# Reordered products in the half-matrix projection for the output layer, and later timing of the reciprocal-denominator statistic in attention

A Trainium2 kernel in Tile, reviewed for correctness before it was run.

## The reference

~~~python
import numpy as np
import jax
import jax.numpy as jnp
def _softmax(x, axis=-1):
    return jax.nn.softmax(x, axis=axis)
def _gelu(x):
    return jax.nn.gelu(x, approximate=True)
def _silu(x):
    return jax.nn.silu(x)
def _sigmoid(x):
    return jax.nn.sigmoid(x)
def _layernorm(x, axis=-1, eps=1e-5):
    m = jnp.mean(x, axis=axis, keepdims=True)
    v = jnp.var(x, axis=axis, keepdims=True)
    return (x - m) / jnp.sqrt(v + eps)
def _scatter_add(tgt, idx, src, axis=0):
    return tgt.at[idx].add(src)
def _segment_sum(src, seg, n):
    return jax.ops.segment_sum(src, seg, n)
kernel_name = 'mk_adj_preln_d2_adj_512_3d8471'
def setup_inputs(seed: int = 0):
    np.random.seed(seed)
    _w = jnp.asarray
    def _rec_inputs():
        import jax
        import jax.numpy as jnp
        _gk = jax.random.key(seed)
        x = -0.0003929 + 0.9999 * jax.random.normal(jax.random.fold_in(_gk, 1), (64, 256, 512), jnp.float32)
        _a = jax.random.bernoulli(jax.random.fold_in(_gk, 2), 0.0625, (256, 256))
        _a = jnp.logical_or(_a, jnp.swapaxes(_a, -1, -2))
        _a = jnp.logical_or(_a, jnp.eye(256, dtype=bool))
        _af = _a.astype(jnp.float32)
        _af = _af * jax.random.uniform(jax.random.fold_in(_gk, 3), (256, 256), jnp.float32, 0.05, 1)
        adj = _af
        return x, adj
    x, adj = _rec_inputs()
    def _L0_gnn_setup():
        import jax, jax.numpy as jnp
        import numpy as np
        B, N, D, O = (8, 4096, 512, 512)
        key = jax.random.key(seed)
        k1, k2, k3, k4 = jax.random.split(key, 4)
        x = jax.random.normal(k1, (B, N, D), dtype=jnp.float32)
        adj = jax.random.uniform(k2, (N, N), dtype=jnp.float32)
        weight = jax.random.normal(k3, (D, O), dtype=jnp.float32) * 0.02
        bias = jax.random.normal(k4, (O,), dtype=jnp.float32) * 0.02
        return {'x': x, 'adj': adj, 'weight': weight, 'bias': bias}
    _L0_gnn_all = _L0_gnn_setup()
    _L0_gnn_in = {k: v for k, v in _L0_gnn_all.items() if k in ('weight', 'bias', )}
    del _L0_gnn_all
    def _L1_gnn_setup():
        import jax, jax.numpy as jnp
        import numpy as np
        B, N, D, H = (4, 2048, 512, 8)
        HD = D // H
        key = jax.random.key(seed)
        ks = jax.random.split(key, 10)
        x = jax.random.normal(ks[0], (B, N, D), dtype=jnp.float32)
        adj = (jax.random.uniform(ks[1], (N, N)) < 0.1).astype(jnp.float32)
        s = 1.0 / np.sqrt(D)
        Wq = jax.random.normal(ks[2], (D, D), dtype=jnp.float32) * s
        Wk = jax.random.normal(ks[3], (D, D), dtype=jnp.float32) * s
        Wv = jax.random.normal(ks[4], (D, D), dtype=jnp.float32) * s
        Wo = jax.random.normal(ks[5], (D, D), dtype=jnp.float32) * s
        bq = jnp.zeros((D,), jnp.float32)
        bk = jnp.zeros((D,), jnp.float32)
        bv = jnp.zeros((D,), jnp.float32)
        bo = jnp.zeros((D,), jnp.float32)
        return {'x': x, 'adj': adj, 'Wq': Wq, 'bq': bq, 'Wk': Wk, 'bk': bk, 'Wv': Wv, 'bv': bv, 'Wo': Wo, 'bo': bo}
    _L1_gnn_all = _L1_gnn_setup()
    _L1_gnn_in = {k: v for k, v in _L1_gnn_all.items() if k in ('Wq', 'bq', 'Wk', 'bk', 'Wv', 'bv', 'Wo', 'bo', )}
    del _L1_gnn_all
    return {
        "x": x,
        "adj": adj,
        "L0_gnn_weight": _L0_gnn_in["weight"],
        "L0_gnn_bias": _L0_gnn_in["bias"],
        "L1_gnn_Wq": _L1_gnn_in["Wq"],
        "L1_gnn_bq": _L1_gnn_in["bq"],
        "L1_gnn_Wk": _L1_gnn_in["Wk"],
        "L1_gnn_bk": _L1_gnn_in["bk"],
        "L1_gnn_Wv": _L1_gnn_in["Wv"],
        "L1_gnn_bv": _L1_gnn_in["bv"],
        "L1_gnn_Wo": _L1_gnn_in["Wo"],
        "L1_gnn_bo": _L1_gnn_in["bo"],
    }
def reference(x, adj, L0_gnn_weight, L0_gnn_bias, L1_gnn_Wq, L1_gnn_bq, L1_gnn_Wk, L1_gnn_bk, L1_gnn_Wv, L1_gnn_bv, L1_gnn_Wo, L1_gnn_bo):
    import jax
    import jax.numpy as jnp
    def _L0_gnn_ref(x, adj, weight, bias):
        import jax, jax.numpy as jnp
        import numpy as np
        B, N, D, O = (8, 4096, 512, 512)
        y = jnp.einsum('nm,bmd->bnd', adj, x)
        out = jnp.einsum('bnd,do->bno', y, weight) + bias
        return out
    def _L1_gnn_ref(x, adj, Wq, bq, Wk, bk, Wv, bv, Wo, bo):
        import jax, jax.numpy as jnp
        import numpy as np
        B, N, D, H = (4, 2048, 512, 8)
        HD = D // H
        b, n, d = x.shape
        q = (x @ Wq + bq).reshape(b, n, H, HD)
        k = (x @ Wk + bk).reshape(b, n, H, HD)
        v = (x @ Wv + bv).reshape(b, n, H, HD)
        scores = jnp.einsum('bqhd,bkhd->bhqk', q, k) / jnp.sqrt(jnp.float32(HD))
        scores = scores + (1.0 - adj)[None, None, :, :] * -1000000000.0
        attn = jax.nn.softmax(scores, axis=-1)
        out = jnp.einsum('bhqk,bkhd->bqhd', attn, v).reshape(b, n, d)
        return out @ Wo + bo
    h = jnp.maximum(_layernorm(x, axis=-1), 0.0)
    x = x + _L0_gnn_ref(h, adj, L0_gnn_weight, L0_gnn_bias)
    h = jnp.maximum(_layernorm(x, axis=-1), 0.0)
    x = x + _L1_gnn_ref(h, adj, L1_gnn_Wq, L1_gnn_bq, L1_gnn_Wk, L1_gnn_bk, L1_gnn_Wv, L1_gnn_bv, L1_gnn_Wo, L1_gnn_bo)
    return x
~~~

## The kernel before

This version passed the check below.

Parts that the change does not touch are left out, as marked.

~~~python
from contextlib import ExitStack
import concourse.bass as bass
import concourse.tile as tile
from concourse import mybir
from concourse.masks import make_identity
from concourse._compat import with_exitstack
F32 = mybir.dt.float32
I32 = mybir.dt.int32
AF = mybir.ActivationFunctionType
ALU = mybir.AluOpType
AX = mybir.AxisListType
P = 128
EPS = 1e-5
SCALE = 1.0 / 8.0
MASKED = -1000000000.0
BOUND = 1.0e22
def load_weight(nc, pool, w, name):
    t = pool.tile([P, w.shape[0] // P, w.shape[1]], F32, name=name)
    nc.sync.dma_start(t, w.rearrange("(c p) o -> p c o", p=P))
    return t
def load_row(queue, pool, b, name):
    t = pool.tile([P, b.shape[0]], F32, name=name)
    queue.dma_start(t, bass.AP(tensor=b.tensor, offset=b.offset, ap=[[0, P], [1, b.shape[0]]]))
    return t
def load_column(nc, pool, b, name):
    t = pool.tile([P, b.shape[0] // P], F32, name=name)
    nc.sync.dma_start(t, b.rearrange("(c p) -> p c", p=P))
    return t
def moments(nc, pool, mv, t, src, name):
    st = pool.tile([P, nc.vector.BN_STATS_DIM], F32, tag="st", name=f"st_{name}_{t}")
    nc.vector.bn_stats(st, src)
    nc.vector.bn_aggr(mv[:, t, :], st)
def norm_scales(nc, pool, mhalf, mv, name):
    n = mv.shape[1]
    rs = pool.tile([P, n], F32, tag="rs", name=f"rs_{name}")
    nb = pool.tile([P, n], F32, tag="nb", name=f"nb_{name}")
# ... lines 37 to 41 left out
def general_path(tc, x, adj, w0, b0, wq, bq, wk, bk, wv, bv, wo, bo, out):
    nc = tc.nc
    B, N, D = x.shape
    H, HD = 8, D // 8
    DC, NT, HP = D // P, N // P, H // 2
    with ExitStack() as ctx:
        const = ctx.enter_context(tc.tile_pool(name="g_const", bufs=1))
        act = ctx.enter_context(tc.tile_pool(name="g_act", bufs=1))
        att = ctx.enter_context(tc.tile_pool(name="g_att", bufs=2))
        small = ctx.enter_context(tc.tile_pool(name="g_small", bufs=2))
        psum = ctx.enter_context(tc.tile_pool(name="g_psum", bufs=1, space=bass.MemoryType.PSUM))
        adj_sb = const.tile([P, NT, N], F32, name="g_adj")
# ... lines 54 to 64 left out
        ident = const.tile([P, P], F32, name="g_ident")
        make_identity(nc, ident)
        mhalf = const.tile([P, NT], F32, name="g_mhalf")
        nc.vector.memset(mhalf, -0.5)
        adjT = const.tile([P, NT, N], F32, name="g_adjT")
        pa = psum.tile([P, NT, N], F32, tag="mm", name="g_pa", bufs=2)
# ... lines 71 to 74 left out
        mask = const.tile([P, NT, N], F32, name="g_mask")
# ... lines 76 to 78 left out
        def body(i):
            xt = act.tile([P, NT, D], F32, name="g_xt")
            nc.sync.dma_start(xt, x[bass.ds(i, 1)].rearrange("b (t p) d -> p (b t) d", p=P))
            mv = small.tile([P, NT, 2], F32, name="g_mv0")
# ... lines 83 to 85 left out
            h = act.tile([P, NT, D], F32, name="g_h")
# ... lines 87 to 89 left out
            yT = act.tile([P, DC, N], F32, name="g_yT")
            for d in range(DC):
                ps = psum.tile([P, N], F32, tag="mm", name=f"g_py{d}", bufs=2)
# ... lines 93 to 96 left out
            x1 = act.tile([P, NT, D], F32, name="g_x1")
            mv = small.tile([P, NT, 2], F32, name="g_mv1")
            for t in range(NT):
                ps = psum.tile([P, D], F32, tag="mm", name=f"g_pw{t}", bufs=2)
# ... lines 101 to 106 left out
            h1T = act.tile([P, DC, N], F32, name="g_h1T")
            for t in range(NT):
                h1 = act.tile([P, D], F32, name="g_h1")
                nc.scalar.activation(h1, x1[:, t, :], AF.Relu, bias=nb[:, t:t + 1], scale=rs[:, t:t + 1])
                ps = psum.tile([P, DC, P], F32, tag="mm", name=f"g_ph{t}", bufs=2)
# ... lines 112 to 116 left out
            for w, bias, n in ((wq_sb, bq_c, "q"), (wk_sb, bk_c, "k")):
                o = act.tile([P, HP, N], F32, name=f"g_{n}T")
                for m in range(HP):
                    ps = psum.tile([P, N], F32, tag="mm", name=f"g_p{n}{m}", bufs=2)
                    for d in range(DC):
                        nc.tensor.matmul(ps, w[:, d, m * P:(m + 1) * P], h1T[:, d, :],
                                         start=(d == 0), stop=(d == DC - 1))
                    nc.scalar.activation(o[:, m, :], ps, AF.Identity, bias=bias[:, m:m + 1])
                qk.append(o)
            v = act.tile([P, NT, D], F32, name="g_v")
            for t in range(NT):
                ps = psum.tile([P, D], F32, tag="mm", name=f"g_pv{t}", bufs=2)
# ... lines 129 to 132 left out
            oT = act.tile([P, HP, N], F32, name="g_oT")
            for hp in range(HP):
                ps = psum.tile([P, 2, NT * N], F32, tag="sc", name=f"g_sc{hp}")
                for t in range(NT):
                    for j in range(2):
                        nc.tensor.matmul(ps[:, j, t * N:(t + 1) * N],
                                         qk[0][j * HD:(j + 1) * HD, hp, t * P:(t + 1) * P],
                                         qk[1][j * HD:(j + 1) * HD, hp, :], start=True, stop=True)
                a = att.tile([P, 2 * NT, N], F32, tag="a", name=f"g_a{hp}")
                nc.vector.scalar_tensor_tensor(a.rearrange("p (j t) m -> p j (t m)", j=2), ps, SCALE, mask_b,
                                               op0=ALU.mult, op1=ALU.add)
                nmax = small.tile([P, 2 * NT], F32, name="g_nmax")
                nc.vector.tensor_reduce(nmax, a, AX.X, ALU.max, negate=True)
                den = small.tile([P, 2 * NT], F32, name="g_den")
                for i4 in range(2 * NT):
                    nc.scalar.activation(a[:, i4, :], a[:, i4, :], AF.Exp, bias=nmax[:, i4:i4 + 1],
                                         accum_out=den[:, i4:i4 + 1])
                rden = small.tile([P, 2 * NT], F32, name="g_rden")
                nc.vector.reciprocal(rden, den)
                for i4 in range(2 * NT):
                    nc.gpsimd.tensor_scalar(a[:, i4, :], a[:, i4, :], rden[:, i4:i4 + 1], None, op0=ALU.mult)
                po = psum.tile([P, N], F32, tag="po", name=f"g_po{hp}")
                aT = att.tile([P, 2, NT, N], F32, tag="aT", name=f"g_aT{hp}")
                for j in range(2):
                    ps = psum.tile([P, NT, N], F32, tag="mm", name=f"g_tr{hp}{j}", bufs=2)
# ... lines 158 to 166 left out
            for t in range(NT):
                ps = psum.tile([P, D], F32, tag="mm", name=f"g_pp{t}", bufs=2)
# ... lines 169 to 192 left out
):
    nc = tc.nc
    B, N, D = x.shape
    H, HD = 8, D // 8
    DC = D // P
    NT = N // P
    GB = 2
    T = GB * NT
    GN = GB * N
    NG = B // GB
    HQ = 2
    HF = D // 2
    assert (N, D, HD, GN) == (256, 512, 64, 512)
    keep = ctx.enter_context(tc.tile_pool(name="keep", bufs=1))
    stats = keep.tile([P, 2, NG * HQ], F32, name="stats")
    flag = keep.tile([1, 1], I32, name="flag")
    main = ExitStack()
    const = main.enter_context(tc.tile_pool(name="const", bufs=1))
    dram = main.enter_context(tc.tile_pool(name="between", bufs=1, space=bass.MemoryType.DRAM))
    xpool = main.enter_context(tc.tile_pool(name="x", bufs=4))
    act = main.enter_context(tc.tile_pool(name="act", bufs=1))
    tmp = main.enter_context(tc.tile_pool(name="tmp", bufs=3))
    small = main.enter_context(tc.tile_pool(name="small", bufs=4))
    psum = main.enter_context(tc.tile_pool(name="psum", bufs=1, space=bass.MemoryType.PSUM))
    main.enter_context(tc.manual_schedule())
    free_banks, bank_of = list(range(8)), {}
    def bank(shape, name):
        i = free_banks.pop(0)
        t = psum.tile(shape, F32, tag=f"bank{i}", name=name)
        bank_of[id(t)] = (i, t)
        return t
    def give(t):
        free_banks.append(bank_of.pop(id(t))[0])
    clock, later, entered = [0], [], [0]
    def after(delay, fn, *args):
        entered[0] += 1
        later.append((clock[0] + delay, entered[0], fn, args))
    def tick():
        clock[0] += 1
        due = sorted((e for e in later if e[0] <= clock[0]), key=lambda e: e[:2])
        later[:] = [e for e in later if e[0] > clock[0]]
        for _, _, fn, args in due:
            fn(*args)
    X, H0, Q, K, V, OT = {}, {}, {}, {}, {}, {}
    NI = P // 32
# ... lines 238 to 241 left out
    def load(g):
        X[g] = xpool.tile([P, T, D], F32, tag="x", name=f"x_{g}")
# ... lines 244 to 248 left out
    X1 = [dram.tile([GB, N, D], F32, name=f"residual_{g}") for g in range(NG)]
    HT = [dram.tile([P, DC, NI, GB, N // NI], F32, name=f"hidden_{g}") for g in range(NG)]
    load(0)
    adj_r = tmp.tile([P, NT, N], F32, tag="u", name="adj_r")
# ... lines 253 to 256 left out
    ident = const.tile([P, P], F32, name="ident")
    make_identity(nc, ident)
    mhalf = const.tile([P, T], F32, name="mhalf")
    nc.vector.memset(mhalf, -0.5)
    ones = const.tile([P, HD], F32, name="ones")
    nc.vector.memset(ones, 1.0)
    adjT = const.tile([P, NT, N], F32, name="adjT")
    def turn_adjacency():
        adj_p = tmp.tile([P, NT, N], F32, tag="u", name="adj_p")
# ... lines 266 to 273 left out
        nc.vector.tensor_copy(adjT, pa)
        give(pa)
    maskT = const.tile([P, NT, N], F32, name="maskT")
    maskT_f = maskT.rearrange("p k n -> p (k n)")
    top = const.tile([P, N], F32, name="top")
    top_b = top[:, None, :].to_broadcast([P, 2 * NT, N])
    def masks():
        adj_sb = tmp.tile([P, NT, N], F32, tag="u", name="adj_sb")
        nc.sync.dma_start(adj_sb, adj.rearrange("(t p) m -> p t m", p=P))
        yield
        pm = bank([P, NT, N], "pm")
        for k in range(NT):
            for t in range(NT):
                nc.tensor.transpose(pm[:, k, t * P:(t + 1) * P], adj_sb[:, t, k * P:(k + 1) * P], ident)
        nc.vector.tensor_scalar(maskT, pm, -1.0, 1.0, op0=ALU.mult, op1=ALU.add)
        give(pm)
        yield
        nc.vector.tensor_scalar(maskT, maskT, MASKED, None, op0=ALU.mult)
        yield
        nc.vector.tensor_scalar(adj_sb, adj_sb, -1.0, 1.0, op0=ALU.mult, op1=ALU.add)
        yield
        nc.vector.tensor_scalar(adj_sb, adj_sb, MASKED, None, op0=ALU.mult)
        yield
        rowmax = small.tile([P, NT], F32, tag="rowmax", name="rowmax", bufs=1)
        nc.vector.tensor_reduce(rowmax, adj_sb, AX.X, ALU.max)
        spread = tmp.tile([P, NT, P], F32, tag="u", name="spread")
        nc.vector.tensor_copy(spread, rowmax[:, :, None].to_broadcast([P, NT, P]))
        yield
        pt = bank([P, N], "pt")
        for t in range(NT):
            nc.tensor.transpose(pt[:, t * P:(t + 1) * P], spread[:, t, :], ident)
        nc.vector.tensor_copy(top, pt)
        give(pt)
    L1 = {}
    def load_layer1(n):
# ... lines 309 to 313 left out
        else:
            bv_c = const.tile([P, DC], F32, name="bv_c")
            wo_sb = const.tile([P, DC, D], F32, name="wo_sb")
# ... lines 317 to 323 left out
    def out_bias():
        wo_sb, bo_r, bv_c = L1["o"]
        bvb = tmp.tile([P, DC, P], F32, tag="u", name="bvb")
        nc.vector.tensor_copy(bvb, bv_c[:, :, None].to_broadcast([P, DC, P]))
        yield
        ps = bank([P, D], "pbo")
        for d in range(DC):
            nc.tensor.matmul(ps, bvb[:, d, :], wo_sb[:, d, :], start=(d == 0), stop=(d == DC - 1))
        nc.vector.tensor_tensor(bo_r, ps, bo_r, op=ALU.add)
        give(ps)
    W = {}
    def weight_sums(eng, w, n, spread=None):
        def part(i, j):
            return w[:, 2 * j:2 * j + 2, i * HF:(i + 1) * HF]
        s = {m: const.tile([P, 2, HF], F32, name=f"w{n}_{m}") for m in ("s1", "s2", "s4")}
        ops = ((s["s1"], part(1, 0), part(1, 1), ALU.add), (s["s2"], s["s1"], part(0, 0), ALU.subtract),
               (part(1, 0), part(0, 0), part(1, 0), ALU.subtract), (s["s4"], part(0, 1), s["s2"], ALU.subtract))
        for i, (o, p, q, op) in enumerate(ops):
            todo = lambda o=o, p=p, q=q, op=op: eng.tensor_tensor(o, p, q, op=op)
            if spread is None:
                todo()
            else:
                after(spread[i], todo)
        W[n] = dict(s, a11=part(0, 0), a12=part(0, 1), a22=part(1, 1), s3=part(1, 0))
    class Halves:
        def __init__(self, name, tokens, which):
            self.tokens = tokens
            self.t = {n: act.tile([P, 2, N], F32, tag=f"{n}{which}", name=f"{n}_{name}")
                      for n in ("t1", "t2", "t3", "t4")}
        def operand(self, n, c=slice(0, 2)):
            if n[0] == "t":
                return self.t[n][:, c, :]
            j, k = int(n[1]) - 1, int(n[2]) - 1
            return self.tokens[k][:, 2 * j:2 * j + 2, :][:, c, :]
        def sums(self, eng, which=("t1", "t2", "t3", "t4"), c=slice(0, 2)):
            args = {"t1": ("b12", "b11"), "t2": ("b22", "t1"), "t3": ("b22", "b12"), "t4": ("b21", "t2")}
            for n in which:
                p, q = args[n]
                eng.tensor_tensor(self.t[n][:, c, :], self.operand(p, c), self.operand(q, c), op=ALU.subtract)
    def product(ps, s, a, halves, b, by_token, start=True, stop=True):
        for m in range(2):
            for c in range(2):
                w, y = s[a][:, c, :], halves.operand(b, c)
                lhs, rhs = (y[:, m * P:(m + 1) * P], w) if by_token else (w[:, m * P:(m + 1) * P], y)
                nc.tensor.matmul(ps[:, m, :], lhs, rhs, start=(start and m + c == 0), stop=(c == 1),
                                 skip_group_check=True)
    def project(s, halves, by_token, name, read, finish, first_half_first=False):
        def new(n):
            return bank([P, 2, N], f"{name}{n}")
        pa = new("a")
        product(pa, s, "a11", halves, "b11", by_token, stop=False)
        u1 = read(pa, 1)
        yield
        if first_half_first:
            pc = new("c")
            product(pc, s, "s1", halves, "t1", by_token, stop=False)
            c22 = read(pc, 0)
            yield
        pb = new("b")
        product(pb, s, "a12", halves, "b21", by_token)
        finish(pb, u1, 0, 0)
        give(pb)
        yield
        product(pa, s, "s2", halves, "t2", by_token, start=False, stop=False)
        u2 = read(pa, 2)
        yield
        if not first_half_first:
            pc = new("c")
            product(pc, s, "s1", halves, "t1", by_token, stop=False)
            c22 = read(pc, 0)
            yield
        product(pa, s, "s3", halves, "t3", by_token, start=False)
        u3 = read(pa, 3)
        finish(pa, c22, 1, 1)
        give(pa)
        yield
        pd = new("d")
        product(pd, s, "a22", halves, "t4", by_token)
        finish(pd, u3, 1, 0)
        give(pd)
        yield
        product(pc, s, "s4", halves, "b22", by_token, start=False)
        finish(pc, u2, 0, 1)
        give(pc)
        yield
    ONCE = {"a12": "b21", "a22": "t4", "s4": "b22"}
    FIRST2 = 4
    W2, spare = {}, []
    def block_sums(n):
        todo = []
        for a in ONCE:
            w = W[n][a]
            def part(i, j):
                return w[:, j, i * P:(i + 1) * P]
            s1, s2, s3, s4 = (spare.pop(0) for _ in range(4))
            W2[n, a] = dict(a11=part(0, 0), a12=part(0, 1), a22=part(1, 1), s1=s1, s2=s2, s3=s3, s4=s4)
            for o, p, q, op in ((s1, part(1, 0), part(1, 1), ALU.add), (s2, s1, part(0, 0), ALU.subtract),
                                (s3, part(0, 0), part(1, 0), ALU.subtract), (s4, part(0, 1), s2, ALU.subtract)):
                todo.append((nc.gpsimd.tensor_tensor, o, p, q, op))
        return todo
    class Blocks:
        def __init__(self, x, t):
            self.x, self.t = x, t
        def operand(self, n):
            if n[0] == "t":
                return self.t[..., {"t1": 0, "t3": 1, "t2": 2, "t4": 3}[n], :]
            return self.x[..., int(n[1]) - 1, int(n[2]) - 1, :]
        def sums(self, eng):
            t, op = self.t, ALU.subtract
            eng.tensor_tensor(t[..., 0:2, :], self.x[..., :, 1, :], self.x[..., 0, :, :], op=op)
            eng.tensor_tensor(t[..., 2, :], self.operand("b22"), t[..., 0, :], op=op)
            eng.tensor_tensor(t[..., 3, :], self.operand("b21"), t[..., 2, :], op=op)
    def product2(own, shared, s, x, by_token, fresh):
        q = own.rearrange("p m (n k) -> p (m n) k", k=P)
        c11, c12, c21, c22 = (q[:, i, :] for i in ((0, 2, 1, 3) if by_token else (0, 1, 2, 3)))
        for o, a, b, start in ((shared[:, 0, :], "a11", "b11", True), (shared[:, 1, :], "s2", "t2", False),
                               (shared[:, 2, :], "s3", "t3", False),
                               (c22 if fresh else shared[:, 3, :], "s1", "t1", fresh),
                               (c11, "a12", "b21", False), (c12, "s4", "b22", False), (c21, "a22", "t4", False)):
            lhs, rhs = s[a], x.operand(b)
            if by_token:
                lhs, rhs = rhs, lhs
            nc.tensor.matmul(o, lhs, rhs, start=start, stop=True, skip_group_check=True)
    def finish2(o, own, shared, u, by_token, fresh):
        def quarters(t):
            return t.rearrange("p m (n k) -> p (m n) k", k=P)
        def spread(i, n):
            return shared[:, i:i + 1, :].to_broadcast([P, n, P])
        q = quarters(o)
        lower = q[:, 1::2, :] if by_token else q[:, 2:4, :]
        right = q[:, 2:4, :] if by_token else q[:, 1::2, :]
        return [(o, own, u), (q, spread(0, 4), q), (q[:, 1:4, :], spread(1, 3), q[:, 1:4, :]),
                (lower, spread(2, 2), lower),
                (right[:, 0, :], quarters(own)[:, 3, :], right[:, 0, :]) if fresh else (right, spread(3, 2), right)]
    def project2(n, halves, blocks, by_token, name, read, target):
        s = W[n]
        def new(i):
            return bank([P, 2, N], f"{name}{i}")
        def once(own, a, i, k, u, fresh):
            shared = bank([P, 4, P], f"{name}r")
            product2(own, shared, W2[n, a], blocks[ONCE[a]], by_token, fresh)
            return own, shared, finish2(target(i, k), own, shared, u, by_token, fresh)
        def finish_all(*products):
            for ops in zip(*(ops for _, _, ops in products)):
                for op in ops:
                    add(*op)
            for own, shared, _ in products:
                give(own)
                give(shared)
        pa = new("a")
        product(pa, s, "a11", halves, "b11", by_token, stop=False)
        u1 = read(pa, 1)
        yield
        pc = new("c")
        product(pc, s, "s1", halves, "t1", by_token, stop=False)
        c22 = read(pc, 0)
        yield
        product(pa, s, "s2", halves, "t2", by_token, start=False, stop=False)
        u2 = read(pa, 2)
        yield
        c12 = once(pc, "s4", 0, 1, u2, False)
        yield
        c11 = once(new("b"), "a12", 0, 0, u1, True)
        finish_all(c12, c11)
        yield
        product(pa, s, "s3", halves, "t3", by_token, start=False)
        u3 = read(pa, 3)
        add(target(1, 1), pa, c22)
        give(pa)
        yield
        finish_all(once(new("d"), "a22", 1, 0, u3, True))
        yield
    def partial(name, n):
        return tmp.tile([P, 2, N], F32, tag="u", name=f"u{n}_{name}")
    def add(o, ps, u):
        nc.vector.tensor_tensor(o, ps, u, op=ALU.add)
    RESIDUAL = {0: (1, 1), 1: (0, 0), 2: (0, 1), 3: (1, 0)}
    def ready(g, moments_at, scales_at, relus_at, biases_at, batches=1):
        xt = X[g]
        mv = small.tile([P, T, 2], F32, tag="mv", name=f"mv0_{g}")
        n = T // batches
        h = []
        def scales(i):
            h.append(norm_scales(nc, small, mhalf, mv[:, i * n:(i + 1) * n, :], f"0_{g}_{i}"))
            if i == 0:
                H0[g] = act.tile([P, T, D], F32, tag="h", name=f"h_{g}", bufs=2)
# ... lines 510 to 515 left out
        for t in range(T):
            after(moments_at[t], moments, nc, small, mv, t, xt[:, t, :], f"0_{g}")
            if (t + 1) % n == 0:
                after(scales_at[t // n], scales, t // n)
            after(relus_at[t], relu, t)
            after(biases_at[t], bias, t)
    def layer0(g):
        xt, h = X.pop(g), H0.pop(g)
        yT = act.tile([P, DC, GN], F32, tag=f"yT{g % 2}", name=f"yT_{g}")
        halves = Halves(f"y_{g}", [yT[:, :, k * N:(k + 1) * N] for k in range(GB)], g % 2 if g < NG - 1 else 0)
        pss = {}
        def adjacency(d, b):
            if d not in pss:
                pss[d] = bank([P, GN], f"py_{g}_{d}")
            for k in range(NT):
# ... lines 531 to 535 left out
        for d in range(DC):
            for b in range(1 if g == 0 else 0, GB):
                adjacency(d, b)
            ps = pss.pop(d)
            nc.scalar.copy(yT[:, d, :], ps)
            give(ps)
            if d >= 2:
                halves.sums(nc.gpsimd, ("t1", "t2"), d - 2)
            if d == 3:
                halves.sums(nc.gpsimd, ("t3", "t4"))
            yield
        mv = small.tile([P, T, 2], F32, tag="mv", name=f"mv1_{g}")
        st = [small.tile([P, 2, nc.vector.BN_STATS_DIM], F32, tag="st1", name=f"st1_{g}_{t}", bufs=8) for t in range(T)]
        h1 = act.tile([P, T, D], F32, tag="h1", name=f"h1_{g}")
        r = act.tile([P, DC * NI, GB, NT, 32], F32, tag="r", name=f"r_{g}")
        done = []
        def read(ps, n):
            o = quarter(xt, *RESIDUAL[n])
            add(o, ps, o)
# ... lines 555 to 564 left out
        def leave_hidden():
            dst = HT[g].rearrange("(j f) d i k n -> i f d j (k n)", f=32)
            for i in range(NI):
                nc.sync.dma_start(dst[i], r[32 * i:32 * i + 32].rearrange("p (d j) k t b -> p d j (k t b)", j=NI))
        def finish(ps, u, i, k):
            o = quarter(xt, i, k)
            add(o, ps, o)
# ... lines 572 to 574 left out
            if done.count(k) == 2:
# ... lines 576 to 578 left out
                rs, nb = norm_scales(nc, small, mhalf, mv[:, s, :], f"1_{g}_{k}")
                wait = 2 if g < NG - 1 else 3
                after(wait, relu, k, rs, nb)
                after(1 if len(done) < 4 else 2, leave_residual, k)
                after(wait + 1, turn, k)
                if len(done) == 4:
                    after(wait + 2, leave_hidden)
        yield from project(W["0"], halves, True, f"w_{g}", read, finish)
    H1T, HH, HO = {}, {}, {}
    def load_hidden(g):
        H1T[g] = xpool.tile([P, GB, DC, N], F32, tag="x", name=f"h1T_{g}")
# ... lines 590 to 592 left out
    def load_residual(g):
        X[g] = xpool.tile([P, T, D], F32, tag="x", name=f"x1_{g}")
        nc.sync.dma_start(X[g], X1[g].rearrange("k (t p) d -> p (k t) d", p=P))
    def hidden_sums(g, *steps):
        HH[g] = Halves(f"h_{g}", [H1T[g][:, k] for k in range(GB)], 0 if g else 1)
        for step, n in zip(steps, ("t1", "t2", "t3", "t4")):
            after(step, HH[g].sums, nc.gpsimd, (n,))
    H2 = {}
    def block_hidden(g, step):
        t = act.tile([P, GB, 4, P], F32, tag="t2", name=f"t2_{g}")
        t4 = act.tile([P, 4, P], F32, tag="t24", name=f"t24_{g}")
# ... lines 604 to 607 left out
        H2[g]["t4"] = last
        after(step, both.sums, nc.gpsimd)
        after(step + 1, last.sums, nc.gpsimd)
    def queries_keys(g):
        for n, store in (("q", Q), ("k", K)):
            store[g] = {}
            bias = L1[n][1]
            def read(ps, m):
                u = partial(f"{n}_{g}", m)
                for c in range(2):
                    f = 2 * (m in (0, 3)) + c
                    nc.scalar.activation(u[:, c, :], ps[:, c, :], AF.Identity, bias=bias[:, f:f + 1])
                return u
            def target(i, k):
                o = store[g][i, k] = act.tile([P, 2, N], F32, tag=f"{n}{i}{k}", name=f"{n}_{g}_{i}{k}")
                return o
            def finish(ps, u, i, k):
                add(target(i, k), ps, u)
            if g < FIRST2:
                yield from project(W[n], HH[g], False, f"{n}_{g}", read, finish)
            else:
                yield from project2(n, HH[g], H2[g], False, f"{n}_{g}", read, target)
    def values(g):
        v = act.tile([P, HQ, GB, NT, HF], F32, tag="yT0", name=f"v_{g}")
        V[g] = {(i, k): v[:, i, k] for i in range(HQ) for k in range(GB)}
        def read(ps, m):
            u = partial(f"v_{g}", m)
            nc.scalar.copy(u, ps)
            return u
        def finish(ps, u, i, k):
            add(V[g][i, k], ps, u)
        if g < FIRST2:
            yield from project(W["v"], HH.pop(g), True, f"v_{g}", read, finish)
        else:
            yield from project2("v", HH.pop(g), H2.pop(g), True, f"v_{g}", read, lambda i, k: V[g][i, k])
    def quarter_of(batch, i):
        return batch.rearrange("(t p) d -> p t d", p=P)[:, :, i * HF:(i + 1) * HF]
    def post(g):
        xt = X.pop(g)
        halves = HO.pop(g)
        done = []
        def read(ps, n):
            o = quarter(xt, *RESIDUAL[n])
            add(o, ps, o)
        def finish(ps, u, i, k):
            o = quarter(xt, i, k)
            add(o, ps, o)
            done.append(k)
            if g == NG - 1:
                nc.sync.dma_start(quarter_of(out[g * GB + k], i), o)
            elif done.count(k) == 2:
                nc.sync.dma_start(out[g * GB + k].rearrange("(t p) d -> p t d", p=P), xt[:, k * NT:(k + 1) * NT, :])
        yield from project(W["o"], halves, True, f"o_{g}", read, finish, first_half_first=True)
    A, AS = {}, {}
    def score(g, qd, sum_delay):
        pair = [act.tile([P, GB, 2 * NT, N], F32, tag="h", name=f"a_{g}_{qd}_{c}", bufs=2) for c in range(2)]
        for c in range(2):
            for b in range(GB):
                ps = [bank([P, NT * N], f"sc_{g}_{qd}_{c}{b}_{j}") for j in range(2)]
                q, k = Q[g][qd, b], K[g][qd, b]
                for kt in range(NT):
                    for j in range(2):
                        nc.tensor.matmul(ps[j][:, kt * N:(kt + 1) * N],
                                         k[j * HD:(j + 1) * HD, c, kt * P:(kt + 1) * P],
                                         q[j * HD:(j + 1) * HD, c, :], start=True, stop=True)
                a = A[c, b] = pair[c][:, b]
                for j in range(2):
                    nc.vector.scalar_tensor_tensor(a[:, j * NT:(j + 1) * NT, :].rearrange("p k n -> p (k n)"),
                                                   ps[j], SCALE, maskT_f, op0=ALU.mult, op1=ALU.add)
                    give(ps[j])
                if g == NG - 1 and c + b == 2:
                    after(2, lambda a: nc.vector.tensor_tensor(a, a, top_b, op=ALU.subtract), a)
                else:
                    nc.gpsimd.tensor_tensor(a, a, top_b, op=ALU.subtract)
                after(3 + 2 * c + b, exponent, a)
                after(sum_delay + 2 * c + b, key_sum, g, qd, c, b)
    def exponent(a):
        nc.scalar.activation(a, a, AF.Exp)
    def key_sum(g, qd, c, b):
        if c + b == 0:
            AS["all"] = act.tile([P, 2, GB, 2, N], F32, tag="h1", name=f"as_{g}_{qd}")
        AS[c, b] = AS["all"][:, c, b]
        a4 = A[c, b].rearrange("p (j k) n -> p j k n", j=2)
        nc.gpsimd.tensor_tensor(AS[c, b], a4[:, :, 0, :], a4[:, :, 1, :], op=ALU.add)
    def attend(g, qd):
        pd = bank([P, GN], f"pden_{g}_{qd}")
        po = [bank([P, GN], f"pav_{g}_{qd}_{f}") for f in range(2)]
        for b in range(GB):
            for h in range(4):
                nc.tensor.matmul(pd[h * 32:(h + 1) * 32, b * N:(b + 1) * N], ones[:, 0:32], AS[h // 2, b][:, h % 2, :],
                                 start=True, stop=True, tile_position=(0, h * 32))
        for b in range(GB):
            v = V[g][qd, b]
            for k in range(NT):
                for f in range(2):
                    for h in range(4):
                        nc.tensor.matmul(po[f][h * 32:(h + 1) * 32, b * N:(b + 1) * N],
                                         v[:, k, h * HD + f * 32:h * HD + f * 32 + 32],
                                         A[h // 2, b][:, (h % 2) * NT + k, :],
                                         start=(k == 0), stop=(k == NT - 1), tile_position=(0, h * 32))
        i = g * HQ + qd
        dens = act.tile([P, 2, GN], F32, tag="yT1", name=f"den_{g}_{qd}")
        den, rden = dens[:, 0, :], dens[:, 1, :]
        nc.scalar.activation(den, pd, AF.Identity, accum_out=stats[:, 0, i:i + 1])
        give(pd)
        def invert(c):
            nc.vector.reciprocal(rden[:, c * P:(c + 1) * P], den[:, c * P:(c + 1) * P])
        early = 2 if g >= FIRST2 and (g, qd) != (NG - 1, 1) else 4
        for c in range(early):
            invert(c)
        if qd == 0:
            OT[g] = act.tile([P, DC, GN], F32, tag="r", name=f"oT_{g}")
            HO[g] = Halves(f"o_{g}", [OT[g][:, :, k * N:(k + 1) * N] for k in range(GB)], 1)
        def divide():
            for c in range(early, 4):
                invert(c)
            for f in range(2):
                nc.vector.tensor_tensor(OT[g][:, 2 * qd + f, :], po[f], rden, op=ALU.mult)
                give(po[f])
            nc.scalar.activation(den, rden, AF.Identity, accum_out=stats[:, 1, i:i + 1])
            if g < NG - 2 or qd == 0:
                HO[g].sums(nc.gpsimd if g < NG - 1 else nc.vector, ("t1",) if qd == 0 else ("t2", "t3", "t4"))
            elif g == NG - 2:
                after(9, HO[g].sums, nc.gpsimd, ("t2", "t3", "t4"))
            else:
                HO[g].sums(nc.vector, ("t2",))
                after(1, HO[g].sums, nc.vector, ("t3", "t4"))
        after(1 if g < NG - 1 or qd else 8, divide)
    def run(gen, steps=99):
        for _ in zip(range(steps), gen):
            tick()
    side = [[] for _ in range(NG)]
    mask_steps, bias_steps = masks(), out_bias()
    STEPS = 11
    for i, n in enumerate("qkvo"):
        side[2 + 2 * i].append((load_layer1, n))
        side[4 + 4 * i].append((lambda n: weight_sums(nc.gpsimd, L1[n][0], n, [2 + STEPS * j for j in range(4)]), n))
    for i in range(2):
        side[13 + i].append((lambda: next(bias_steps, None),))
    for i in range(7):
        side[20 + i].append((lambda: next(mask_steps, None),))
    ready(0, (0, 0, 2, 2), (0, 2), (1, 1, 3, 3), (5, 5, 6, 6), batches=2)
    load(1)
    tick()
    turn_adjacency()
    tick()
    weight_sums(nc.vector, w0_sb, "0", (0, 0, 6, 7))
    load(2)
    tick()
    tick()
    for g in range(NG):
        for fn, *args in side[g]:
            fn(*args)
        if g == 0:
            ready(1, (1, 2, 3, 4), (5,), (6, 7, 8, 9), (7, 8, 9, 10))
            ready(2, (8, 8, 10, 11), (12,), (16, 17, 18, 19), (17, 18, 19, 20))
        elif g + 2 < NG:
            ready(g + 2, (1, 4, 7, 8), (9,), (16, 17, 18, 19), (17, 17, 18, 19))
        if g == NG - 2:
# ... lines 767 to 783 left out
    for g in range(NG):
# ... lines 785 to 790 left out
        for t in range(T):
            after(9 + t, lambda t, xt: nc.gpsimd.tensor_tensor(xt[:, t, :], xt[:, t, :], L1["o"][1], op=ALU.add), t, X[g])
        if g == 0:
            for n, tag in ((4 * DC, "w0_sb"), (4, "w0_s1"), (4, "w0_s2"), (4, "w0_s4"), (4, "adjT"), (4, "b0_r")):
                t = const.tile([P, n, P], F32, tag=tag, name=f"spare_{tag}")
                spare.extend(t[:, i, :] for i in range(n))
        if g < 3:
            for i, work in enumerate(block_sums("qkv"[g])):
                after(4 + i // 2, *work)
        if g + 1 < NG:
            run(queries_keys(g + 1))
        else:
            run(post(g - 1))
        attend(g, 1)
# ... lines 805 to 816 left out
    bad = tmp.tile([P, 2 * NG * HQ], F32, tag="u", name="bad")
    worst = small.tile([P, 1], F32, tag="worst", name="worst", bufs=1)
    nc.vector.tensor_scalar(bad, stats.rearrange("p s i -> p (s i)"), BOUND, None, op0=ALU.is_gt)
    nc.vector.tensor_reduce(worst, bad, AX.X, ALU.max)
    pf = bank([1, 1], "pf")
    nc.tensor.matmul(pf, worst, ones[:, 0:1], start=True, stop=True)
    nc.vector.tensor_copy(flag, pf)
    give(pf)
    run(last)
    main.close()
# ... lines 827 to 829 left out
_INS = ['x', 'adj', 'L0_gnn_weight', 'L0_gnn_bias', 'L1_gnn_Wq', 'L1_gnn_bq', 'L1_gnn_Wk', 'L1_gnn_bk',
        'L1_gnn_Wv', 'L1_gnn_bv', 'L1_gnn_Wo', 'L1_gnn_bo']
_OUTS = [((64, 256, 512), 'float32')]
def kernel(**inputs):
    import numpy as _np
    import concourse.bacc as _bacc
    import concourse.tile as _tile
    from concourse import mybir as _mybir
    from concourse.bass_utils import run_bass_kernel_spmd as _run
    nc = _bacc.Bacc("TRN2", target_bir_lowering=False, num_devices=1)
    arrays, args = {}, []
    for name in _INS:
        a = _np.ascontiguousarray(inputs[name])
        arrays[f"in_{name}_dram"] = a
        args.append(nc.dram_tensor(f"in_{name}_dram", a.shape, _mybir.dt.from_np(a.dtype), kind="ExternalInput").ap())
    for i, (shape, dtype) in enumerate(_OUTS):
        dt = _mybir.dt.from_np(_np.dtype(dtype))
        args.append(nc.dram_tensor(f"out_{i}_dram", shape, dt, kind="ExternalOutput").ap())
# ... lines 848 to 853 left out
~~~

## The change

The output projection already starts with the two products that need only the first head half. The change also moves the `s2`·`t2` product ahead of `a12`·`b21`, so that the shared `pa` accumulation moves on sooner, and it renames the switch to `c_early`. In `attend`, the scalar-engine pass that sums `rden` into `stats` feeds only the overflow flag. It is queued three steps after the division so that the scalar engine does not stand waiting on the reciprocals in front of more urgent work.

~~~diff
--- before.py
+++ after.py
@@ -366,33 +366,38 @@
                 w, y = s[a][:, c, :], halves.operand(b, c)
                 lhs, rhs = (y[:, m * P:(m + 1) * P], w) if by_token else (w[:, m * P:(m + 1) * P], y)
                 nc.tensor.matmul(ps[:, m, :], lhs, rhs, start=(start and m + c == 0), stop=(c == 1),
                                  skip_group_check=True)
-    def project(s, halves, by_token, name, read, finish, first_half_first=False):
+    def project(s, halves, by_token, name, read, finish, c_early=False):
         def new(n):
             return bank([P, 2, N], f"{name}{n}")
         pa = new("a")
         product(pa, s, "a11", halves, "b11", by_token, stop=False)
         u1 = read(pa, 1)
         yield
-        if first_half_first:
+        if c_early:
             pc = new("c")
             product(pc, s, "s1", halves, "t1", by_token, stop=False)
             c22 = read(pc, 0)
             yield
-        pb = new("b")
-        product(pb, s, "a12", halves, "b21", by_token)
-        finish(pb, u1, 0, 0)
-        give(pb)
-        yield
+        def c11():
+            pb = new("b")
+            product(pb, s, "a12", halves, "b21", by_token)
+            finish(pb, u1, 0, 0)
+            give(pb)
+        if not c_early:
+            c11()
+            yield
         product(pa, s, "s2", halves, "t2", by_token, start=False, stop=False)
         u2 = read(pa, 2)
         yield
-        if not first_half_first:
+        if not c_early:
             pc = new("c")
             product(pc, s, "s1", halves, "t1", by_token, stop=False)
             c22 = read(pc, 0)
-            yield
+        else:
+            c11()
+        yield
         product(pa, s, "s3", halves, "t3", by_token, start=False)
         u3 = read(pa, 3)
         finish(pa, c22, 1, 1)
         give(pa)
@@ -656,9 +661,9 @@
             if g == NG - 1:
                 nc.sync.dma_start(quarter_of(out[g * GB + k], i), o)
             elif done.count(k) == 2:
                 nc.sync.dma_start(out[g * GB + k].rearrange("(t p) d -> p t d", p=P), xt[:, k * NT:(k + 1) * NT, :])
-        yield from project(W["o"], halves, True, f"o_{g}", read, finish, first_half_first=True)
+        yield from project(W["o"], halves, True, f"o_{g}", read, finish, c_early=True)
     A, AS = {}, {}
     def score(g, qd, sum_delay):
         pair = [act.tile([P, GB, 2 * NT, N], F32, tag="h", name=f"a_{g}_{qd}_{c}", bufs=2) for c in range(2)]
         for c in range(2):
@@ -723,9 +728,9 @@
                 invert(c)
             for f in range(2):
                 nc.vector.tensor_tensor(OT[g][:, 2 * qd + f, :], po[f], rden, op=ALU.mult)
                 give(po[f])
-            nc.scalar.activation(den, rden, AF.Identity, accum_out=stats[:, 1, i:i + 1])
+            after(3, lambda: nc.scalar.activation(den, rden, AF.Identity, accum_out=stats[:, 1, i:i + 1]))
             if g < NG - 2 or qd == 0:
                 HO[g].sums(nc.gpsimd if g < NG - 1 else nc.vector, ("t1",) if qd == 0 else ("t2", "t3", "t4"))
             elif g == NG - 2:
                 after(9, HO[g].sums, nc.gpsimd, ("t2", "t3", "t4"))
~~~

## The check

The check is the build for the chip, then a run in the instruction-level simulator with its race detector on. The run must end, and the outputs must be finite and agree with the reference within bounds. The ways it can end:

A. it passes
B. a data race: two accesses to the same memory (SBUF, PSUM or DRAM) that nothing orders, a PSUM bank conflict among them
C. a semaphore race: a wait that different increments can meet, or an increment or clear that is not ordered with a wait and can change what the wait sees
D. deadlock or hang: instructions wait on each other for ever, whether the build finds the cycle, the simulator stops, or the run times out
E. NaN or inf turns up in an output or on the way
F. wrong values: finite, but they differ from the reference by more than the check allows
G. a read of memory that was never written or still holds another tile's data, or an access out of bounds
H. the build refuses the kernel: no space, an operand or instruction that the hardware rules do not allow, or a check of the builder such as low-precision accumulation
I. the chip stops the program with an error

## The review, before the run

The kernel runs under `tc.manual_schedule()`, so emission order, driven by `tick()` and `after`, is the order on each engine. The risk therefore lies in who emits before whom. Here NG = 32.

**Step count of `project`.** With `c_early` the yields are a11, s1, s2, c11, s3, a22, s4, which makes seven, as before. Without it the order is unchanged. `c11` closes over `u1` correctly.

**PSUM.** At most `pa`, `pc` and `pb` are open together, as in the old order. Add the two `po` banks of a pending division and five of eight banks are in use. Each accumulation keeps its own bank. `start=False` on s2 and s3 still adds onto `pa`, and vector reads in between do not disturb the written bits (the Trainium skill, "PSUM — Partial Sum Buffer").

**Residual quarters in `post`.** Each quarter receives the same additions. The order of `finish` calls stays (0,0), (1,1), (1,0), (0,1), so the `done` counts and output DMAs are unchanged.

**`t2` read one step earlier.** This is tight only for g = 30, where the sums come from `after(9, HO[g].sums, nc.gpsimd, ...)` inside a division one tick after `attend(30, 1)`. They are therefore emitted at tick 10. `values(31)` takes seven ticks, and the argument below gives one more before `post(30)`. Its third step then falls after tick 10, so `t2` is written first. For g = 31, `t2` is emitted in the division itself, and a post started after `attend` reaches step three later than that.

**The delayed statistic.** `after(3, lambda: nc.scalar.activation(den, rden, ...))` touches both halves of `dens`, which is `act.tile([P, 2, GN], F32, tag="yT1", ...)` in a pool with `bufs=1`. There is one slot. The delayed access must be emitted before the next `attend` writes its own `den`.

- For g < 31 the division comes one tick after `attend` and the statistic at tick 4. The next `attend` is at least seven ticks away, so this is safe.
- For g = 31, qd = 0 the division is queued with `after(1 if g < NG - 1 or qd else 8, divide)`, so it falls at tick 8 and the statistic now at tick 11.

The distance from `attend(31, 0)` to `attend(31, 1)` can be bounded although some lines are not shown. `run(post(g - 1))` stands directly before `attend(g, 1)` and gives seven ticks. Let e be the ticks between `attend(31, 0)` and that run.

The old division at tick 8 used `dens` and had to precede the new `den` write, so e + 7 ≥ 8. The same division first writes `OT[31]`, tag `"r"`, also one slot. It had to follow the last read of `OT[30]` in the seventh step of `post(30)`, so e + 7 ≤ 8. Hence e = 1, and `attend(31, 1)` is emitted right after tick 8.

`attend(31, 1)` then emits `nc.scalar.activation(den, pd, ...)`, the first write of a new `yT1` tile. The old tile's last access is the statistic due at tick 11. That access is also on the scalar engine and comes later in program order. The new write waits for the slot, the slot waits for the statistic, and the statistic stands behind the write. That is a slot cycle, and the build should find it. This line deserves the least trust.

**Flag read.** The last statistic is due four ticks after `attend(31, 1)`. `bad` reads all of `stats` before the final `run(last)`. If the hidden lines take fewer than four ticks, a never-written column is read. That would be a second fault, but the slot cycle would show first.

**Numerics.** The same products are summed in the same order within a quarter.

What remains open is whether the manual schedule may hoist the delayed scalar instruction. The hand-placed delays say it does not.

Chances: A 14%, B 2%, C 1%, D 69%, E 3%, F 2%, G 7%, H 2%, I 0%.

Forecast: D

## The result

The version deadlocked.

~~~text
DeadlockException: Deadlock detected!
Tile den_31_1_20993 (needed by I-20994, InstActivation from kernel.py::716) is waiting for a slot of tag 'yT1' of pool 'act' (bufs=1); all of that tag's slots are held by den_31_0_20842.
If the tiles on a line above must be live at the same time, raise bufs= for their tag or give some of them another tag.
  line 853, in kernel: with _tile.TileContext(nc) as tc:
~~~

## The repair

A later version passed the same check. Against the failing version:

~~~diff
--- before.py
+++ after.py
@@ -717,25 +717,30 @@
         give(pd)
         def invert(c):
             nc.vector.reciprocal(rden[:, c * P:(c + 1) * P], den[:, c * P:(c + 1) * P])
         early = 2 if g >= FIRST2 and (g, qd) != (NG - 1, 1) else 4
         for c in range(early):
             invert(c)
         if qd == 0:
             OT[g] = act.tile([P, DC, GN], F32, tag="r", name=f"oT_{g}")
             HO[g] = Halves(f"o_{g}", [OT[g][:, :, k * N:(k + 1) * N] for k in range(GB)], 1)
+        def note():
+            nc.scalar.activation(den, rden, AF.Identity, accum_out=stats[:, 1, i:i + 1])
         def divide():
             for c in range(early, 4):
                 invert(c)
             for f in range(2):
                 nc.vector.tensor_tensor(OT[g][:, 2 * qd + f, :], po[f], rden, op=ALU.mult)
                 give(po[f])
-            after(3, lambda: nc.scalar.activation(den, rden, AF.Identity, accum_out=stats[:, 1, i:i + 1]))
+            if g < NG - 1:
+                after(3, note)
+            else:
+                note()
             if g < NG - 2 or qd == 0:
                 HO[g].sums(nc.gpsimd if g < NG - 1 else nc.vector, ("t1",) if qd == 0 else ("t2", "t3", "t4"))
             elif g == NG - 2:
                 after(9, HO[g].sums, nc.gpsimd, ("t2", "t3", "t4"))
             else:
                 HO[g].sums(nc.vector, ("t2",))
                 after(1, HO[g].sums, nc.vector, ("t3", "t4"))
         after(1 if g < NG - 1 or qd else 8, divide)
     def run(gen, steps=99):
~~~

## Which parts matter

Each of these was run through the same check:

- only the part of the repair at lines 726 to 726 (from `def divide():`) of the failing version: deadlocked, as before

## Why

**The fault.** Two lines together cause it. The delay is `after(3, lambda: nc.scalar.activation(den, rden, AF.Identity, accum_out=stats[:, 1, i:i + 1]))`. The storage is `dens = act.tile([P, 2, GN], F32, tag="yT1", ...)` in a pool with `bufs=1`. The delayed pass reads `rden` and writes `den`, both halves of `dens`. It is therefore the last access to that tile, and the tile's only slot cannot be freed before it.

**Code order for the last group.** NG is 32, so the last g is 31. Take the clock at `attend(31, 0)` as 0.

1. `attend(31, 0)` writes `den_31_0` with `nc.scalar.activation(den, pd, ...)` and takes the `yT1` slot.
2. `after(1 if g < NG - 1 or qd else 8, divide)` makes the division due at tick 8.
3. The division now queues the statistic three ticks further on, at tick 11.
4. `run(post(g - 1))` runs the seven steps of `project`, and `attend(g, 1)` follows on the next line. `attend(31, 1)` emits its own `nc.scalar.activation(den, pd, ...)`, the first write of `den_31_1`.
5. The statistic of `den_31_0` would be emitted only after that.

Let D be the number of ticks from `attend(31, 0)` to `attend(31, 1)`. Some lines between them are left out, but the two results bound D. The earlier version emitted the statistic at tick 8 and passed, so D is at least 8. This version emits it at tick 11 and deadlocks, so D is at most 10. Both versions take seven steps in `post`, so D is the same in both.

**The message.** In code order, the new write comes first on the scalar engine and the old tile's statistic comes second. The write (`kernel.py::716`, the line before `give(pd)`) waits for the slot held by `den_31_0`. That slot waits for the statistic, and the statistic stands behind the write on the same engine. The kernel is under `tc.manual_schedule()`, and the build did not move the statistic forward. It reported `den_31_1` "waiting for a slot of tag 'yT1' of pool 'act' (bufs=1)", held by `den_31_0`.

**Why only the last group.** For g below 31 the division is due one tick after `attend` and the statistic four ticks after it. The fourteen ticks of `run(queries_keys(g + 1))`, seven each for the queries and the keys, separate `attend(g, 0)` from `attend(g, 1)`. The gap from `attend(g, 1)` to the next group is not printed, but the repair keeps the delay there and passes.

**The repair.** The working lines are the branch `if g < NG - 1: after(3, note)` with `else: note()`. For g = 31 the statistic is again emitted inside the division, for qd = 0 at tick 8. It then precedes the first write of `den_31_1`, and the slot can be freed. This cures the fault: it restores the order that passed and leaves the check with nothing to report.

The definition of `note` only gives the body a name. On its own (the part at line 726) nothing calls it, and that run deadlocked as before. The branch cannot stand without the definition, because it calls `note`. The reordering of `project` under `c_early` is untouched by the repair and has no part in the fault.

**Not settled.** The branch also returns `(31, 1)` to the immediate form. The deadlock needs only `(31, 0)`. Whether a delayed statistic of `(31, 1)` would still reach `stats` before `bad` reads it depends on lines that are left out. Raising `bufs` for `yT1`, as the message suggests, would also break the cycle if space allows (not run).

## On a chip

The build stops, so no program reaches a chip. The Trainium skill's PSUM page says that the scalar engine's queue is strict FIFO, so if the same order were built with the slot wait in it, that engine would wait for an instruction behind the waiting one and hang. Without the wait, by the code, the reciprocals of `attend(31, 1)` could overwrite the old `rden` before the statistic had read it, so that the overflow flag would rest on the wrong data, and the statistic's own write to `den` could land on the new denominators; neither was run.

## The review in hindsight

The review was right. The deciding step was to ask, for the delayed statement, which tile it touches last and when that tag is next written. Setting tick 11 against the first `yT1` write of `attend(31, 1)` gave both the waiter and the holder that the tool named. Noticing that g = 31, qd = 0 alone uses the delay of 8 led it there.

One step is weaker than it reads: "It had to follow the last read of `OT[30]` in the seventh step of `post(30)`, so e + 7 ≤ 8." The write of `OT[31]` is on the vector engine and that last read is a matmul on the tensor engine. A slot wait between two engines need not close a cycle, so the earlier version's pass does not prove that order. The exact value e = 1 is thus not established. The conclusion needed only that fewer than 11 ticks pass, and the run shows that.

The last doubt, whether the delayed scalar instruction could be hoisted, could not be closed from the printed lines alone. The deadlock closed it.

## What to carry to other kernels

When an instruction is moved later in a hand-ordered schedule, list every tile it touches and check that it still comes before the next first write of each tag with `bufs=1`. If the moved access and that next write are on one engine, coming after it means a slot deadlock. Add up nested delays for each trip, especially the last, where a special case may already hold a longer delay: here 8 plus 3 overran the gap in the last group, while 1 plus 3 fitted the gaps of the groups before it.
